# A change to a kernel

A Trainium2 kernel in raw Bass. Each change is traced through the code before it is run; then its result is given, and at the end why.

## The inputs

From the reference program:

~~~python
kernel_name = 'mk_prb_d4_jaxref_r8_578ae8'
~~~

The reference program's inputs, by name, type and shape:

~~~text
L0_attn_x: float32 [8, 512, 128]
L0_attn_Wq: float32 [128, 128]
L0_attn_bq: float32 [128]
L0_attn_Wk: float32 [128, 128]
L0_attn_bk: float32 [128]
L0_attn_Wv: float32 [128, 128]
L0_attn_bv: float32 [128]
L0_attn_temperature: float32 [16, 1, 1]
L0_ffn_w_gate: int32 [384, 128]
L0_ffn_w_up: int32 [384, 128]
L0_ffn_w_down: int32 [128, 384]
L1_attn_Wq: float32 [128, 128]
L1_attn_bq: float32 [128]
L1_attn_Wk: float32 [128, 128]
L1_attn_bk: float32 [128]
L1_attn_Wv: float32 [128, 128]
L1_attn_bv: float32 [128]
L1_attn_Wo: float32 [128, 128]
L1_attn_bo: float32 [128]
L1_ffn_r1_w: float32 [64, 134]
L1_ffn_r1_b: float32 [64]
L1_ffn_r2_w: float32 [32, 64]
L1_ffn_w_up: float32 [32, 512, 128]
L1_ffn_w_down: float32 [32, 128, 256]
L1_ffn_a_up: float32 [16, 256, 128]
L1_ffn_a_down: float32 [16, 128, 128]
L2_attn_Wq: float32 [128, 128]
L2_attn_Wk: float32 [128, 128]
L2_attn_Wv: float32 [128, 128]
L2_attn_Wm1: float32 [32, 128]
L2_attn_bm1: float32 [32]
L2_attn_Wm2: float32 [16, 32]
L2_attn_bm2: float32 [16]
L2_attn_Wproj: float32 [128, 128]
L2_attn_Wfc: float32 [512, 128]
L2_attn_Wcp: float32 [128, 512]
L2_ffn_w_g: float32 [8, 128]
L2_ffn_c_fc: float32 [8, 128, 512]
L2_ffn_c_proj: float32 [8, 512, 128]
L3_attn_Wq: float32 [128, 128]
L3_attn_Wk: float32 [128, 128]
L3_attn_Wv: float32 [128, 128]
L3_attn_Wb: float32 [128, 4]
L3_attn_conv_q_w: float32 [128, 4]
L3_attn_conv_k_w: float32 [128, 4]
L3_attn_conv_v_w: float32 [128, 4]
L3_attn_ms_w3: float32 [128, 3]
L3_attn_ms_w15: float32 [128, 15]
L3_attn_ms_w31: float32 [128, 31]
L3_attn_kernel_mix_w: float32 [96, 32]
L3_attn_channel_mixer_w: float32 [128, 128]
L3_attn_fusion_w1: float32 [140, 256]
L3_attn_fusion_b1: float32 [256]
L3_attn_fusion_w2: float32 [256, 12]
L3_attn_fusion_b2: float32 [12]
L3_attn_o_norm_w: float32 [32]
L3_attn_Wo: float32 [128, 128]
L3_ffn_v_first: float32 [4, 256, 128]
L3_ffn_capital_shares: float32 [3]
L3_ffn_ln1_w: float32 [128]
L3_ffn_ln1_b: float32 [128]
L3_ffn_ln2_w: float32 [128]
L3_ffn_ln2_b: float32 [128]
L3_ffn_Wr: float32 [128, 128]
L3_ffn_Wv: float32 [128, 128]
L3_ffn_Wo: float32 [128, 128]
L3_ffn_Ws: float32 [128, 128]
L3_ffn_K_rwkv: float32 [2, 128, 512]
L3_ffn_V_rwkv: float32 [2, 512, 128]
L3_ffn_conf_rwkv: float32 [2, 128]
L3_ffn_W1: float32 [128, 128]
L3_ffn_W2: float32 [128, 128]
L3_ffn_W3: float32 [128, 128]
L3_ffn_conf_trans: float32 [128]
L3_ffn_w_diff: float32 [128]
L3_ffn_W_aff: float32 [128, 3]
L3_ffn_W_bridge: float32 [128, 128]
~~~

## The kernel

This version passes the check below. Parts that the changes do not touch are left out, as marked.

~~~python
import itertools
from contextlib import ExitStack
import numpy as np
import concourse.bass as bass
from concourse import mybir
F32 = mybir.dt.float32
I32 = mybir.dt.int32
U32 = mybir.dt.uint32
BF16 = mybir.dt.bfloat16
ALU = mybir.AluOpType
ACT = mybir.ActivationFunctionType
AX = mybir.AxisListType
NB, T, C = 8, 512, 128
R = T // 128
# ... lines 15 to 17 left out
EPS = 1e-5
class Core:
    def __init__(self, nc, ctx):
        self.nc, self.ctx, self.sems = nc, ctx, []
    def sb(self, name, shape, dt=F32):
        return self.ctx.enter_context(self.nc.sbuf_tensor(name, shape, dt))
    def ps(self, name, shape, dt=F32):
        return self.ctx.enter_context(self.nc.psum_tensor(name, shape, dt))
    def sem(self, name):
        self.sems.append(self.nc.alloc_semaphore(name))
        return self.sems[-1]
    def recycle_sems(self):
        self.nc.clear_and_free_semaphores(self.sems)
# ... lines 31 to 84 stand in the diff
RIGHT_PART = (0, 1, 0, 2, 0, 1)
def split_parts(v, x, rest, parts):
    v.tensor_copy(parts[0], x)
    v.drain()
    v.tensor_tensor(rest, x, parts[0], ALU.subtract)
    v.drain()
    v.tensor_copy(parts[1], rest)
    v.drain()
    v.tensor_tensor(rest, rest, parts[1], ALU.subtract)
    v.drain()
    return v.tensor_copy(parts[2], rest)
def load_heads(sp, rows, dst, b, half, order, sem):
    for t in range(TERMS):
        sp.dma_start(dst[HD * t:HD * t + HD, 8 * half:8 * half + 8],
                     rows[b, order[t], half].rearrange("(h i) s -> i h s", i=HD)).then_inc(sem, 16)
LEFT_COPIES = ((0, 0, 3), (1, 3, 2), (2, 5, 1))
RIGHT_RUNS = ((0, 0, 3), (0, 3, 2), (0, 5, 1))
def spill_left(sp, rows, parts, sem):
    for part, t, n in LEFT_COPIES:
        sp.dma_start(rows[:, t:t + n], parts[:, part].unsqueeze(1).broadcast_to([128, n, T])).then_inc(sem, 16)
def spill_right(sp, rows, parts, sem):
    for part, t, n in RIGHT_RUNS:
        sp.dma_start(rows[:, t:t + n], parts[:, part:part + n]).then_inc(sem, 16)
def load_rows(eng, rows, dst, sem):
    for x in range(2):
        eng.dma_start(dst[64 * x:64 * x + HD * TERMS],
                      rows.rearrange("(x p d) t s -> x (d t) p s", x=2, d=HD)[x]).then_inc(sem, 16)
def attention0(nc, g, w):
    ctx = ExitStack()
    with ctx:
# ... lines 115 to 118 left out
        with c1:
# ... lines 120 to 132 left out
            with nc.Block() as block:
                @block.sync
                def _(sp):
                    for t, src in ((Wq[:], w["L0_attn_Wq"]), (Wk[:], w["L0_attn_Wk"]), (Wv[:], w["L0_attn_Wv"]),
                                   (bkv[:, 0], w["L0_attn_bk"].unsqueeze(0).broadcast_to([128, C])),
                                   (bkv[:, 1], w["L0_attn_bv"].unsqueeze(0).broadcast_to([128, C])),
                                   (bq[:], w["L0_attn_bq"].unsqueeze(1)),
                                   (temp[:], w["L0_temp_rows"])):
                        sp.dma_start(t, src).then_inc(S["loaded"], 16)
# ... lines 142 to 162 left out
                def _(pe):
                    pe.wait_ge(S["loaded"], 7 * 16)
                    with pe.Fori(0, NB // 2) as i:
                        for s in range(2):
                            pe.wait_ge(S["xb_ready"], i * 2 + s + 1)
                            xr = xb[:, s].rearrange("c (p r) -> c r p", r=R)
                            for n, W in enumerate((Wk, Wv)):
                                for r in range(R):
                                    pe.matmul(ps[s][:, n, r * C:(r + 1) * C], xr[:, r], W[:], start=True, stop=True)
                            pe.matmul(ps[s][:, 2], Wq[:], xb[:, s], start=True, stop=True).then_inc(S["projected"], 1)
                @block.scalar
                def _(a):
                    a.wait_ge(S["loaded"], 7 * 16)
                    with a.Fori(0, NB // 2) as i:
                        for s in range(2):
                            b = i * 2 + s
                            a.wait_ge(S["projected"], b + 1)
                            a.activation(QT[:, b], ps[s][:, 2].rearrange("c (p r) -> c r p", r=R), ACT.Identity,
                                         bias=bq[:]).then_inc(S["q_read"], 1)
                @block.vector
                def _(v):
                    v.wait_ge(S["loaded"], 7 * 16)
                    with v.Fori(0, NB // 2) as i:
                        for s in range(2):
# ... lines 187 to 189 left out
                            for n in range(2):
                                m = v.tensor_tensor(KV[:, s, n * T:(n + 1) * T].rearrange("p (r c) -> p r c", r=R),
                                                ps[s][:, n].rearrange("p (r c) -> p r c", r=R),
                                                bkv[:, n].unsqueeze(1).broadcast_to([128, R, C]), ALU.add)
# ... lines 194 to 210 left out
        S = {n: g.sem(f"a0_{n}") for n in (
            "zeroed", "scores_ready", "max_ready", "exp_ready", "scale_ready", "used", "added")}
# ... lines 213 to 224 left out
        with nc.Block() as block:
            @block.sync
            def _(sp):
                def load(b, s):
                    load_rows(sp, rows_k[b], Kh[:, s], rows_sem[s])
                    load_rows(sp, rows_v[b], Vh[:, s], rows_sem[s])
                load(0, 0)
                load(1, 1)
                with sp.Fori(0, NB // 2 - 1) as i:
                    for s in range(2):
                        sp.wait_ge(S["scores_ready"], (i * 2 + s) * NU + NU)
                        load(i * 2 + s + 2, s)
            @block.vector
            def _(v):
                v.memset(QS[:], 0.0)
                v.drain()
                def row_max(b, u):
                    rd, i, r, r1, q = unit(u)
                    v.wait_ge(S["scores_ready"], b * NU + u + 1)
                    v.tensor_reduce(nmax[:, rd % 2, r1, :, q], ps_s[u % 3][:], AX.X, ALU.max,
                                    negate=True).then_inc(S["max_ready"], 1)
                def scale_q(b, rd):
                    i, rr = divmod(rd, 2)
                    v.wait_ge(S["exp_ready"], b * NU + rd * 4 + 4)
                    v.reciprocal(rZ[:, rd % 2], Z[:, rd % 2])
# ... lines 250 to 252 left out
                    v.tensor_tensor(qs, qt, rZ[:, rd % 2].rearrange("c r x q -> c r (x q)").unsqueeze(3).broadcast_to(
# ... lines 254 to 339 left out
            def _(sp):
                for t, n in zip(wi, ("L0_wgT", "L0_wuT", "L0_wdT")):
                    sp.dma_start(t[:], w[n]).then_inc(S["loaded"], 16)
# ... lines 343 to 363 left out
            def _(a):
                with a.Fori(0, NB) as b:
                    for m_ in range(NH):
                        a.wait_ge(S["gu"], b * NH + m_ + 1)
                        if m_:
                            a.wait_ge(S["h"], b * NH + m_)
                        a.activation(sig[:], ps_g[:, m_], ACT.Sigmoid).then_inc(S["sig"], 1)
# ... lines 371 to 384 left out
def attention1(nc, g, w):
# ... lines 386 to 388 left out
    with ctx:
# ... lines 390 to 394 left out
        with c1:
# ... lines 396 to 411 left out
            with nc.Block() as block:
                @block.sync
                def _(sp):
                    for t, src in ((W, w["L1_W"]), (bqk, w["L1_bqk"]),
                                   (bv, w["L1_attn_bv"].unsqueeze(0).broadcast_to([128, C])), (trig, w["rope"])):
                        sp.dma_start(t[:], src).then_inc(S["loaded"], 16)
# ... lines 418 to 427 left out
                def _(pool):
                    pool.sem_inc(S["free"], 2)
                    for s in range(2):
                        pool.tensor_copy(xb[:, s], g.XT[:, s]).then_inc(S["xb_ready"], 1)
                    with pool.Fori(0, NB // 2 - 1) as i:
                        for s in range(2):
                            pool.wait_ge(S["v_done"], i * 2 + s + 1)
                            pool.tensor_copy(xb[:, s], g.XT[:, i * 2 + s + 2]).then_inc(S["xb_ready"], 1)
                        for s in range(2):
                            pool.wait_ge(spilled[s], i * NSP + NSP)
                            pool.sem_inc(S["free"], 1)
# ... lines 439 to 487 left out
        NM = H0 * R // 2
# ... lines 489 to 518 left out
        with nc.Block() as block:
            @block.sync
            def _(sp):
                sp.dma_start(bo[:], w["L1_attn_bo"].unsqueeze(0).broadcast_to([128, C])).then_inc(S["loaded"], 16)
# ... lines 523 to 623 left out
            def _(v):
                def row_max(m, hf, u):
# ... lines 626 to 628 left out
                    v.tensor_reduce(out, ps_f[u % 2][:], AX.X, ALU.max, negate=True).then_inc(S["max_ready"], 1)
                def turn_back(m):
                    v.wait_ge(S["z_turned"], m + 1)
                    v.reciprocal(rZ[:].rearrange("p r z -> p (r z)"), ps_p[:, 0:R * 16]).then_inc(S["rz_ready"], 1)
                def normalise(m, hf):
                    v.wait_ge(S["spread"], m + 1)
                    v.tensor_tensor(OZ[:, hf], OZ[:, hf], ps_p[:], ALU.mult).then_inc(S["out_ready"], 1)
# ... lines 636 to 661 left out
            def _(a):
                def copy_max(m, first=False):
# ... lines 664 to 666 left out
                    a.copy(maxT[:], ps_p[0:NM, 0:128]).then_inc(S["max_copied"], 1)
                def copy_out(m, hf):
                    a.wait_ge(S["used"], (m + 1) * NRD)
                    a.copy(OZ[:, hf], ps_o[:]).then_inc(S["oz_copied"], 1)
                def body(b, s, has_prev, has_next):
                    for hf in range(2):
                        m = b * 2 + hf
                        for u in range(NU):
# ... lines 675 to 678 left out
                            for x in range(2):
# ... lines 680 to 682 left out
                                a.activation(E[:, u % NE, x], ps_s[x][:], ACT.Exp, scale=SCALE
# ... lines 684 to 688 left out
            def _(pe):
# ... lines 690 to 701 left out
                def turn_max(m, hf):
                    pe.wait_ge(S["max_ready"], m * NU + NU)
                    pe.matmul(ps_p[0:NM, 0:128], nmax[:, hf], g.ident[:], start=True, stop=True
# ... lines 705 to 731 left out
                def spread(m):
                    pe.wait_ge(S["rz_wide"], m + 1)
                    for r in range(R):
                        z = pe.matmul(ps_p[:, r * 128:(r + 1) * 128],
                                      rZw[:, r], g.ident[:], start=True, stop=True)
# ... lines 737 to 789 left out
def attention2(nc, g, w):
    NT = C * HD // 128
# ... lines 792 to 794 left out
    with ctx:
# ... lines 796 to 819 left out
        with nc.Block() as block:
            @block.sync
            def _(sp):
                for t, n in ((Wk, "L2_Wk"), (Wv, "L2_Wv"), (Wq, "L2_Wq"), (Wm1, "L2_Wm1"), (bm1, "L2_bm1"),
                             (Wm2, "L2_Wm2"), (bm2, "L2_bm2"), (pick, "L2_pick"), (Wp, "L2_Wp"), (Wfc, "L2_Wfc"),
                             (Wcp, "L2_Wcp")):
                    sp.dma_start(t[:], w[n]).then_inc(S["loaded"], 16)
            @block.tensor
            def _(pe):
                pe.wait_ge(S["loaded"], 11 * 16)
                with pe.Fori(0, NB) as b:
# ... lines 831 to 859 left out
                    for r in range(R):
                        m = pe.transpose(ps_t[:, r * 128:(r + 1) * 128], yn[:, r], g.ident[:])
# ... lines 862 to 875 left out
            def _(a):
                with a.Fori(0, NB) as b:
                    a.wait_ge(S["hid_done"], b + 1)
                    a.activation(hid[:], ps_t[0:32, :], ACT.Relu, bias=bm1[:]).then_inc(S["hid_ready"], 1)
                    for t in range(NT):
# ... lines 881 to 885 left out
                        a.activation(keep[:, t % 2], gate[:, t % 2], ACT.Identity, scale=-1.0, bias=1.0
                                     ).then_inc(S["gate_ready"], 1)
                    a.wait_ge(S["summed"], b * NT + NT)
                    a.copy(yT[:], ps_y[:]).then_inc(S["yT_ready"], 1)
                    a.wait_ge(S["ms_ready"], b + 1)
                    a.activation(rms[:], ms[:], ACT.Sqrt).then_inc(S["rms_ready"], 1)
                    a.wait_ge(S["yn_turned"], b + 1)
                    a.copy(ynT[:].rearrange("c (p r) -> c r p", r=R), ps_t[:].rearrange("c (r p) -> c r p", r=R)
# ... lines 894 to 900 left out
            def _(v):
                with v.Fori(0, NB) as b:
# ... lines 903 to 921 left out
                    v.tensor_reduce(ms[:], yn[:], AX.X, ALU.add)
# ... lines 923 to 925 left out
                    v.reciprocal(ms[:], rms[:])
                    v.drain()
                    v.tensor_tensor(yn[:], y[:], ms[:].unsqueeze(2).broadcast_to([128, R, C]), ALU.mult
# ... lines 929 to 935 left out
def top_two(v, P, hits, tops, rev, eq, rest, q):
    shape = list(P.shape)
    def bc(t):
        return t.unsqueeze(2).broadcast_to(shape)
    src = P
    for n in range(2):
        v.tensor_reduce(tops[n], src, AX.X, ALU.max)
        v.drain()
        v.tensor_tensor(eq, src, bc(tops[n]), ALU.is_equal)
        v.drain()
        v.tensor_tensor(eq, eq, rev.unsqueeze(1).broadcast_to(shape), ALU.mult)
        v.drain()
        v.tensor_reduce(q, eq, AX.X, ALU.max)
        v.drain()
        v.tensor_tensor(hits[n], eq, bc(q), ALU.is_equal)
        v.drain()
        if n == 0:
            v.scalar_tensor_tensor(rest, hits[0], -1e30, P, ALU.mult, ALU.add)
            v.drain()
            src = rest
# ... lines 956 to 964 left out
    v.tensor_scalar(f, slot, 0.0, 1.0e6, ALU.is_equal, ALU.mult)
    v.drain()
    v.tensor_tensor(f, f, slot, ALU.add)
    v.drain()
    v.tensor_scalar(f, f, -1.0, None, ALU.add)
    v.drain()
    v.tensor_copy(idx_put, f)
    v.drain()
def dispatch(nc, g, tag, slots, n_slots, idx_put):
    put = g.sem(f"{tag}_put")
# ... lines 975 to 980 stand in the diff
                        slots, bass.IndirectOffsetOnAxis(ap=idx_put[n][:, t:t + 1], axis=0),
                        g.XN[:, t // R, t % R, :], None, bounds_check=n_slots - 1, oob_is_err=False).then_inc(put, 16)
            pool.wait_ge(put, 16 * 2 * NB * R)
def combine(nc, g, tag, outs, idx_get, weight):
    ctx = ExitStack()
    with ctx:
        k = Core(nc, ctx)
        Y = k.sb(f"{tag}_got", [128, 2, NB * R, C])
        got = [g.sem(f"{tag}_got{b}") for b in range(NB)]
        with nc.Block() as block:
            @block.gpsimd
            def _(pool):
                for t in range(NB * R):
                    for n in range(2):
                        pool.indirect_dma_start(
                            Y[:, n, t, :], None, outs,
                            bass.IndirectOffsetOnAxis(ap=idx_get[n][:, t:t + 1], axis=0)).then_inc(got[t // R], 16)
            @block.vector
            def _(v):
                for b in range(NB):
                    v.wait_ge(got[b], 16 * 2 * R)
                    for n in range(2):
                        for r in range(R):
                            t = b * R + r
                            v.scalar_tensor_tensor(g.X[:, b, r, :], Y[:, n, t, :], weight[n][:, t:t + 1],
                                                   g.X[:, b, r, :], ALU.mult, ALU.add)
                        v.drain()
def turn_rows(nc, g, tag, src, dst, E):
    ctx = ExitStack()
    with ctx:
        k = Core(nc, ctx)
        one = k.sb(f"{tag}_one", [128, R, E])
        ps = k.ps(f"{tag}_turned", [128, T])
        staged, turned, read = (g.sem(f"{tag}_{n}") for n in ("staged", "turned", "read"))
        with nc.Block() as block:
            @block.vector
            def _(v):
                with v.Fori(0, NB) as b:
                    v.tensor_copy(one[:], src[:, b]).then_inc(staged, 1)
                    v.drain()
                    v.wait_ge(turned, b + 1)
            @block.tensor
            def _(pe):
                with pe.Fori(0, NB) as b:
                    pe.wait_ge(staged, b + 1)
                    for r in range(R):
                        m = pe.matmul(ps[0:E, r * 128:(r + 1) * 128], one[:, r], g.ident[:], start=True, stop=True)
                    m.then_inc(turned, 1)
                    pe.wait_ge(read, b + 1)
            @block.scalar
            def _(a):
                with a.Fori(0, NB) as b:
                    a.wait_ge(turned, b + 1)
                    a.copy(dst[:, b].rearrange("e (p r) -> e r p", r=R),
                           ps[0:E, :].rearrange("e (r p) -> e r p", r=R)).then_inc(read, 1)
def ffn1(nc, g, w):
    NE, CAP = 32, int(1.25 * NTOK / 32)
    NS = NE * CAP
    HALF = CAP // 2
    ctx = ExitStack()
    with ctx:
        k = Core(nc, ctx)
        NT = NB * R
        P = k.sb("f1_P", [128, NT, NE])
# ... lines 1045 to 1051 left out
        xn = g.XN[:].rearrange("p b r c -> p (b r) c")
        def bc(t, shape):
            return t.unsqueeze(2).broadcast_to(shape)
        c1 = ExitStack()
        with c1:
# ... lines 1057 to 1059 left out
            stats = k1.sb("f1_stats", [128, NT, 6])
# ... lines 1061 to 1067 left out
            with nc.Block() as block:
                @block.sync
                def _(sp):
                    for t, n in ((r1a, "L1_r1a"), (r1b, "L1_r1b"), (b1, "L1_b1"), (r2, "L1_r2"), (rev, "rev32")):
                        sp.dma_start(t[:], w[n]).then_inc(S["loaded"], 16)
                @block.vector
                def _(v):
                    def col(n):
                        return stats[:, :, n:n + 1].rearrange("p t o -> p (t o)")
                    v.tensor_reduce(q[:], xn, AX.X, ALU.add)
                    v.tensor_reduce(col(2), xn, AX.X, ALU.min)
                    v.tensor_reduce(col(3), xn, AX.X, ALU.max)
                    v.tensor_tensor(tmp[:], xn, xn, ALU.mult)
                    v.drain()
                    v.tensor_reduce(col(4), tmp[:], AX.X, ALU.add)
                    v.tensor_scalar(col(0), q[:], 1.0 / C, None, ALU.mult)
                    v.drain()
                    v.tensor_tensor(tmp[:], xn, bc(col(0), [128, NT, C]), ALU.subtract)
# ... lines 1086 to 1088 left out
                    v.tensor_reduce(q[:], tmp[:], AX.X, ALU.add)
# ... lines 1090 to 1095 left out
                    v.tensor_reduce(q[:], tmp[:], AX.X, ALU.add)
# ... lines 1097 to 1100 left out
                    with v.Fori(0, NB) as b:
                        v.tensor_copy(stb[:], stats[:].rearrange("p (b r) s -> p b r s", r=R)[:, b]
# ... lines 1103 to 1107 left out
                def _(a):
                    a.wait_ge(S["sums"], 1)
                    for n in (1, 4):
                        c = stats[:, :, n:n + 1].rearrange("p t o -> p (t o)")
                        a.activation(c, c, ACT.Sqrt).then_inc(S["roots"], 1)
                    with a.Fori(0, NB) as b:
                        a.wait_ge(S["turned"], b + 1)
                        a.copy(stT[:].rearrange("s (p r) -> s r p", r=R), ps_t[0:6, :].rearrange("s (r p) -> s r p", r=R)
# ... lines 1116 to 1119 left out
                def _(pe):
                    pe.wait_ge(S["loaded"], 5 * 16)
                    with pe.Fori(0, NB) as b:
                        pe.wait_ge(S["staged"], b + 1)
                        for r in range(R):
                            m = pe.matmul(ps_t[0:6, r * 128:(r + 1) * 128], stb[:, r], g.ident[:], start=True, stop=True)
# ... lines 1126 to 1137 left out
        with c2:
# ... lines 1139 to 1142 left out
            with nc.Block() as block:
                @block.vector
                def _(v):
                    v.tensor_reduce(q[:], P[:], AX.X, ALU.max)
                    v.drain()
                    v.tensor_tensor(P[:], P[:], bc(q[:], SH), ALU.subtract).then_inc(sub, 1)
                    v.wait_ge(ex, 1)
                    v.tensor_reduce(sum4[:], P[:].rearrange("p t (n l) -> p t l n", l=4), AX.X, ALU.add)
                    v.drain()
                    v.tensor_reduce(sum2[:], sum4[:].rearrange("p t (m l) -> p t m l", l=2), AX.X, ALU.add)
                    v.drain()
                    v.tensor_reduce(q[:], sum2[:], AX.X, ALU.add)
                    v.drain()
                    v.reciprocal(tops[0][:], q[:])
                    v.drain()
                    v.tensor_tensor(P[:], P[:], bc(tops[0][:], SH), ALU.mult)
# ... lines 1159 to 1165 left out
                    v.reciprocal(q[:], slot[0][:])
# ... lines 1167 to 1170 left out
                def _(a):
                    a.wait_ge(sub, 1)
                    a.activation(P[:], P[:], ACT.Exp).then_inc(ex, 1)
        c3 = ExitStack()
        with c3:
# ... lines 1176 to 1190 left out
            with nc.Block() as block:
                @block.sync
                def _(sp):
                    for p in range(NQ):
                        sp.dma_start(SQ[32 * p:32 * p + 32], ST[:, 2 * p:2 * p + 2].rearrange("e b t -> e (b t)")
                                     ).then_inc(S["spread"], 16)
                    for t, n in ((fold, "fold"), (before, "before"), (base, "L1_base")):
                        sp.dma_start(t[:], w[n]).then_inc(S["spread"], 16)
                @block.vector
                def _(v):
# ... lines 1201 to 1226 left out
                    v.tensor_tensor(need[:], need[:], ps_c[:, 2:3], ALU.subtract)
# ... lines 1228 to 1245 left out
                    for n in range(2):
                        v.tensor_tensor(hits[n][:], hits[n][:], Dt, ALU.mult)
                        v.drain()
                        v.tensor_reduce(slot[n][:], hits[n][:], AX.X, ALU.add)
# ... lines 1250 to 1252 left out
                def _(pe):
# ... lines 1254 to 1262 left out
                    for bq in range(2):
                        for r in range(R):
                            m = pe.matmul(ps_d[:, bq, r],
                                          D[:].rearrange("e (b p r) -> e b r p", b=2, r=R)[:, bq, r], g.ident[:],
                                          start=True, stop=True)
                    m.then_inc(S["D_turned"], 1)
        dispatch(nc, g, "f1", g.slots1, NS, idx_put)
        c4 = ExitStack()
        with c4:
# ... lines 1272 to 1287 left out
            with nc.Block() as block:
                @block.sync
                def _(sp):
                    rows = g.slots1.rearrange("(e p two) c -> e p two c", p=HALF, two=2)
                    def load(e, s):
                        sp.dma_start(xe[:, s], rows[e]).then_inc(loaded[s], 16)
# ... lines 1294 to 1357 left out
                def _(pool):
                    out_rows = g.outs1.rearrange("(e p two) c -> e p two c", p=HALF, two=2)
                    pool.sem_inc(S["free"], 2)
                    with pool.Fori(0, NE // 2) as i:
                        for s in range(2):
                            pool.wait_ge(S["y_ready"], i * 2 + s + 1)
                            pool.dma_start(out_rows[i * 2 + s], ye[:, s]).then_inc(stored[s], 16)
                        for s in range(2):
                            pool.wait_ge(stored[s], i * 16 + 16)
                            pool.sem_inc(S["free"], 1)
        combine(nc, g, "f1", g.outs1, idx_get, tops)
def ffn2(nc, g, w):
    NE, CAP = 8, int(1.25 * NTOK * 2 / 8)
    NT = NB * R
    KE = 2 * NE
    ctx = ExitStack()
    with ctx:
# ... lines 1375 to 1385 left out
        with c1:
# ... lines 1387 to 1391 left out
            with nc.Block() as block:
                @block.sync
                def _(sp):
                    sp.dma_start(wg[:], w["L2_wg"]).then_inc(S["loaded"], 16)
                    sp.dma_start(rev[:], w["rev32"][:, 32 - NE:32]).then_inc(S["loaded"], 16)
                @block.vector
                def _(v):
# ... lines 1399 to 1405 left out
                    v.tensor_tensor(q[:], tops[1][:], tops[0][:], ALU.subtract).then_inc(S["gap_ready"], 1)
# ... lines 1407 to 1415 left out
                def _(a):
                    a.wait_ge(S["gap_ready"], 1)
                    a.activation(q[:], q[:], ACT.Exp).then_inc(S["exp_ready"], 1)
                @block.tensor
                def _(pe):
                    pe.wait_ge(S["loaded"], 32)
                    with pe.Fori(0, NB) as b:
                        pe.wait_ge(S["xb_ready"], b + 1)
                        for r in range(R):
                            m = pe.matmul(ps_l[:, r], xb[:].rearrange("c (p r) -> c r p", r=R)[:, r], wg[:],
                                          start=True, stop=True)
                        m.then_inc(S["logits"], 1)
        c3 = ExitStack()
        with c3:
            k3 = Core(nc, c3)
            HT = k3.sb("f2_HT", [KE, NB, T])
# ... lines 1432 to 1438 left out
            flat = HT[:].rearrange("e b t -> e (b t)")
            with nc.Block() as block:
                @block.sync
                def _(sp):
                    sp.dma_start(after[:], w["L2_after"]).then_inc(S["loaded"], 16)
                    sp.dma_start(base[:], w["L2_base"]).then_inc(S["loaded"], 16)
                @block.vector
                def _(v):
# ... lines 1447 to 1457 left out
                    v.scalar_tensor_tensor(flat, pre[:], base[:], valid[:], ALU.add, ALU.mult).then_inc(S["D_ready"], 1)
# ... lines 1459 to 1464 left out
                def _(pe):
                    pe.wait_ge(S["loaded"], 32)
                    pe.wait_ge(S["total_ready"], 1)
                    pe.matmul(ps_c[:], after[:], total[:], start=True, stop=True).then_inc(S["off_ready"], 1)
                    pe.wait_ge(S["D_ready"], 1)
                    for t in range(NT):
                        m = pe.matmul(ps_d[:, t], HT[:].rearrange("e b (p r) -> e b r p", r=R)[:, t // R, t % R],
                                      g.ident[0:KE, 0:KE], start=True, stop=True)
                    m.then_inc(S["D_turned"], 1)
# ... lines 1474 to 1501 left out
                def _(sp):
                    def load(t, s):
                        sp.dma_start(xe[:, s].rearrange("p h c -> p (h c)"), in_rows[t]).then_inc(xl[s], 16)
                    load(0, 0)
                    load(1, 1)
                    with sp.Fori(0, NI - 1) as i:
                        for t in range(TI):
                            sp.wait_ge(S["x_turned"], i * TI + t + 1)
                            load(i * TI + t + 2, t % 2)
                    for t in range(TI - 2):
                        sp.wait_ge(S["x_turned"], (NI - 1) * TI + t + 1)
                        load((NI - 1) * TI + t + 2, t % 2)
# ... lines 1514 to 1570 left out
                def _(v):
                    with v.Fori(0, NI) as i:
                        for t in range(TI + 1):
                            if t < TI:
                                v.wait_ge(S["x_turned"], i * TI + t + 1)
                                v.tensor_copy(xT[:, t % 2], ps_x[:, t % 2, 0:TS]).then_inc(S["xT_ready"], 1)
                            if t:
                                v.wait_ge(S["r_ready"], i * TI + t)
                                v.tensor_tensor(hd[:, (t - 1) % 2], hr[:, (t - 1) % 2], hr[:, (t - 1) % 2], ALU.mult
                                                ).then_inc(S["h_ready"], 1)
# ... lines 1581 to 1595 left out
def ffn3(nc, g, w):
    NT = NB * R
    NF = 4
    ctx = ExitStack()
    with ctx:
        k = Core(nc, ctx)
        SG = k.sb("f3_SG", [C, NB, T])
        HT = k.sb("f3_HT", [C, NB, T])
# ... lines 1604 to 1607 left out
            def _(sp):
                sp.dma_start(ln_cols[:], w["L3_ln"]).then_inc(loaded_ln, 16)
                sp.wait_ge(loaded_ln, 16)
        c1 = ExitStack()
        with c1:
            k1 = Core(nc, c1)
            rows = k1.sb("f3_rows", [128, NB, R, C])
# ... lines 1615 to 1620 left out
            with nc.Block() as block:
                @block.sync
                def _(sp):
                    sp.dma_start(W[:], w["L3_mix"]).then_inc(S["loaded"], 16)
# ... lines 1625 to 1641 left out
                def _(a):
                    with a.Fori(0, NB) as b:
                        a.wait_ge(S["rvs_done"], b + 1)
                        a.activation(rg[:], ps_r[:], ACT.Sigmoid).then_inc(S["r_ready"], 1)
                        a.copy(st[:], ps_s[:]).then_inc(S["st_ready"], 1)
                        a.wait_ge(S["s2_done"], b + 1)
                        a.activation(SG[:, b], ps_2[:], ACT.Sigmoid).then_inc(S["sg_ready"], 1)
                        a.wait_ge(S["o_done"], b + 1)
                @block.vector
                def _(v):
                    with v.Fori(0, NB) as b:
                        v.wait_ge(S["r_ready"], b + 1)
                        v.tensor_tensor(pr[:], rg[:], ps_v[:], ALU.mult).then_inc(S["p_ready"], 1)
                        v.wait_ge(S["o_done"], b + 1)
                        v.tensor_tensor(g.XN[:, b], g.XN[:, b], ps_o[:].rearrange("p (r c) -> p r c", r=R), ALU.add)
                        v.drain()
                        v.tensor_tensor(g.X[:, b], g.X[:, b], g.XN[:, b], ALU.add)
                        v.drain()
            layer_norm(nc, g, "3b", g.XN, rows, HT, scale=ln_cols[:, 2:3], bias=ln_cols[:, 3:4])
        c2 = ExitStack()
        with c2:
# ... lines 1663 to 1681 left out
            with nc.Block() as block:
                @block.sync
                def _(sp):
                    for t, src in ((bidw, w["L3_bidw"]), (cap, w["L3_ffn_capital_shares"].unsqueeze(0).broadcast_to([128, 3])),
                                   (rev, w["rev32"][:, 29:32]), (K, w["L3_K"]), (V, w["L3_V"]), (W, w["L3_W13"])):
                        sp.dma_start(t[:], src).then_inc(S["loaded"], 16)
# ... lines 1688 to 1718 left out
                def _(a):
                    with a.Fori(0, NB) as b:
                        a.wait_ge(S["bids_ready"], b + 1)
                        a.activation(conf[:], bids[:, :, 0:4], ACT.Sigmoid).then_inc(S["conf_ready"], 1)
                        for n in range(2 * NF):
                            a.wait_ge(S["h_done"], b * 8 + n + 1)
                            a.activation(hr[:, n], ps_h[n % 3][:], ACT.Relu).then_inc(S["relu_ready"], 1)
# ... lines 1726 to 1769 left out
def attention3(nc, g, w):
# ... lines 1771 to 1774 left out
    NM = NB * NC * H
    ctx = ExitStack()
    with ctx:
# ... lines 1778 to 1782 left out
        mats = nc.dram_tensor("a3_mats", (NB * NC, CH, H, CH), F32, kind="Internal").ap()
        invs = nc.dram_tensor("a3_invs", (NB, H, NC, CH, CH), F32, kind="Internal").ap()
        c1 = ExitStack()
        with c1:
# ... lines 1787 to 1803 left out
            with nc.Block() as block:
                @block.sync
                def _(sp):
                    for t, n in ((W, "L3_Wqkvb"), (cw, "L3_cw"), (low, "L3_low"), (hm, "L3_hm"), (ones_h, "L3_ones_h")):
                        sp.dma_start(t[:], w[n]).then_inc(S["loaded"], 16)
                    with sp.Fori(0, NB) as b:
                        sp.wait_ge(S["k_ready"], b + 1)
                        for n, src in (("q", y[:, 0]), ("k", y[:, 1]), ("vb", vb[:]), ("kb", kb[:])):
                            sp.dma_start(spill[n][b], src).then_inc(spilled[0], 16)
# ... lines 1813 to 1835 left out
                def _(a):
                    with a.Fori(0, NB) as b:
                        for n in range(3):
                            a.wait_ge(S["proj_done"], b * 4 + n + 1)
                            a.copy(pre[:, n, 3:3 + T], ps_p[n][:]).then_inc(S["pre_ready"], 1)
# ... lines 1841 to 1846 left out
                        a.activation(nrm[:], ps_n[:], ACT.Sqrt, bias=small[:]).then_inc(S["roots_ready"], 1)
# ... lines 1848 to 1890 left out
                def _(pool):
                    pool.sem_inc(S["free"], 1)
                    with pool.Fori(0, NB) as b:
                        pool.wait_ge(spilled[0], b * 64 + 64)
                        pool.wait_ge(spilled[1], b * 16 + 16)
                        pool.sem_inc(S["free"], 1)
        c2 = ExitStack()
        with c2:
            k2 = Core(nc, c2)
            NG = NM // 128
# ... lines 1901 to 1905 left out
            with nc.Block() as block:
                @block.sync
                def _(sp):
                    src = mats.rearrange("(g b n) c h e -> g b h n c e", g=NG, b=2)
                    for t in range(NG):
                        for b in range(2):
                            for h in range(H):
                                p0 = b * 64 + h * 16
                                sp.dma_start(M[p0:p0 + 16, t], src[t, b, h]).then_inc(S["loaded"], 16)
# ... lines 1915 to 1919 left out
                    sp.wait_ge(S["stored"], NG * 16)
                @block.vector
                def _(v):
                    v.wait_ge(S["loaded"], (NG * 8 + 1) * 16)
                    for i in range(1, CH):
                        pv = prod[:, 0:NG * i * i].rearrange("p (t e j) -> p t e j", e=i, j=i)
                        uv = upd[:, 0:NG * i].rearrange("p (t e) -> p t e", e=i)
                        v.tensor_tensor(pv, M[:, :, i, 0:i].unsqueeze(2).broadcast_to([128, NG, i, i]),
                                        M[:, :, 0:i, 0:i].rearrange("p t j e -> p t e j"), ALU.mult)
                        v.drain()
                        v.tensor_reduce(uv, pv, AX.X, ALU.add)
# ... lines 1931 to 1933 left out
                    v.tensor_tensor(M[:].rearrange("p t c e -> p t (c e)"), M[:].rearrange("p t c e -> p t (c e)"),
                                    eye[:].rearrange("p c e -> p (c e)").unsqueeze(1).broadcast_to([128, NG, CH * CH]),
                                    ALU.add).then_inc(S["solved"], 1)
        c3 = ExitStack()
        with c3:
# ... lines 1939 to 1957 left out
            with nc.Block() as block:
# ... lines 1959 to 1980 left out
                def _(v):
                    v.wait_ge(S["const"], 16)
                    with v.Fori(0, NB) as b:
# ... lines 1984 to 1989 left out
                        for n, src in (("invT", invT), ("kbs", kbs), ("q", q), ("k", kk), ("ks", ks)):
                            for h in range(H):
                                m = v.tensor_scalar(big[n][:, :, 32 * h:32 * h + 32],
                                                    src[:].rearrange("p (n c) -> p n c", c=CH), hm[:, h:h + 1], None,
# ... lines 1994 to 1998 left out
                        for grp in range(4):
                            v.wait_ge(S["l_done"], b * 4 + grp + 1)
                            v.tensor_tensor(big["al"][:, 4 * grp:4 * grp + 4], ps_l[grp % 2][:],
                                            incl[:].unsqueeze(1).broadcast_to([128, 4, 128]), ALU.mult
                                            ).then_inc(S["l_read"], 1)
                        v.drain()
                        for n in range(NC):
                            if n:
                                v.wait_ge(S["wS_done"], b * (NC - 1) + n)
                                v.tensor_tensor(u2[:, n], u[:, n], ps_c[:, n], ALU.subtract).then_inc(S["u2_ready"], 1)
# ... lines 2009 to 2020 left out
                def _(a):
                    with a.Fori(0, NB) as b:
                        for grp in range(4):
                            a.wait_ge(S["w_done"], b * 4 + grp + 1)
                            a.copy(big["wT"][:, 4 * grp:4 * grp + 4], ps_w[grp % 2][:]).then_inc(S["w_read"], 1)
                        a.wait_ge(S["o_done"], b + 1)
# ... lines 2027 to 2061 left out
        with c4:
# ... lines 2063 to 2087 left out
            with nc.Block() as block:
                @block.sync
                def _(sp):
                    for t, n in ((MKT, "L3_MKT"), (CM, "L3_attn_channel_mixer_w"), (taps, "L3_taps"), (W1, "L3_W1"),
                                 (b1, "L3_b1"), (W2, "L3_W2"), (b2, "L3_b2"), (nw, "L3_nw"), (Wo, "L3_attn_Wo")):
                        sp.dma_start(t[:], w[n]).then_inc(S["loaded"], 16)
                    with sp.Fori(0, NB) as b:
                        sp.wait_ge(S["free"], b + 1)
                        sp.dma_start(br[:, 1], spill["o"][b]).then_inc(S["delta_loaded"], 16)
                @block.tensor
                def _(pe):
# ... lines 2099 to 2109 left out
                    def gates(b):
                        for c in range(2):
                            cs = slice(c * 128, (c + 1) * 128)
                            pe.matmul(ps_h[:, c], W1[:, 0, cs], g.XT[:, b], start=True, stop=False)
                        pe.wait_ge(S["ab_ready"], b + 1)
                        for c in range(2):
                            cs = slice(c * 128, (c + 1) * 128)
# ... lines 2117 to 2146 left out
                def _(a):
                    with a.Fori(0, NB) as b:
                        a.wait_ge(S["br_ready"], b + 1)
                        a.activation(ab[:], br[:], ACT.Abs, scale=1.0 / D).then_inc(S["ab_ready"], 1)
# ... lines 2151 to 2157 left out
                        a.activation(o2[:], ps_s[:], ACT.Sqrt, scale=1.0 / D, bias=eps[:]).then_inc(S["root_ready"], 1)
                        a.wait_ge(S["o_ready"], b + 1)
                @block.vector
                def _(v):
# ... lines 2162 to 2179 left out
                    with v.Fori(0, NB) as b:
# ... lines 2181 to 2192 left out
                        v.tensor_tensor(lg[:], lg[:], mx[:].unsqueeze(1).broadcast_to([C, 3, T]), ALU.subtract
# ... lines 2194 to 2202 left out
                        v.reciprocal(lg[:, 0], mx[:])
# ... lines 2204 to 2208 left out
                        v.reciprocal(mx[:], o2[:])
# ... lines 2210 to 2216 left out
def build(nc, w, out):
    ctx = ExitStack()
    with ctx:
        g = Core(nc, ctx)
        g.X = g.sb("X", [128, NB, R, C])
        g.XN = g.sb("XN", [128, NB, R, C])
        g.XT = g.sb("XT", [C, NB, T])
        g.ident = g.sb("ident", [128, 128])
        g.slots1 = nc.dram_tensor("slots1", (5120, C), F32, kind="Internal").ap()
        g.outs1 = nc.dram_tensor("outs1", (5120, C), F32, kind="Internal").ap()
# ... lines 2227 to 2232 stand in the diff
        with nc.Block() as block:
            @block.vector
            def _(v):
# ... lines 2236 to 2251 stand in the diff
            "f0": lambda: ffn0(nc, g, w),
            "ln1": lambda: layer_norm(nc, g, "1", g.X, g.XN, g.XT),
            "a1": lambda: attention1(nc, g, w),
            "f1": lambda: ffn1(nc, g, w),
            "ln2": lambda: layer_norm(nc, g, "2", g.X, g.XN, g.XT),
            "f2": lambda: ffn2(nc, g, w),
            "ln3": lambda: layer_norm(nc, g, "3", g.X, g.XN, g.XT),
            "a3": lambda: attention3(nc, g, w),
            "f3": lambda: ffn3(nc, g, w),
            "a2": lambda: attention2(nc, g, w),
        }
        for s in STAGES:
            g.recycle_sems()
            run[s]()
        stored = g.sem("stored")
# ... lines 2267 to 2272 stand in the diff
    a = {n: np.ascontiguousarray(v) for n, v in inputs.items()}
    f = np.float32
    a["identity"] = np.eye(128, dtype=f)
    a["L0_temp_rows"] = np.repeat(a["L0_attn_temperature"].reshape(H0, 1), HD, axis=0)
    a["L0_wgT"] = a["L0_ffn_w_gate"].T
    a["L0_wuT"] = a["L0_ffn_w_up"].T
    a["L0_wdT"] = a["L0_ffn_w_down"].T.reshape(3, 128, C).transpose(1, 0, 2).reshape(128, 3 * C)
    swap = np.arange(C) ^ 1
    q, k_ = a["L1_attn_Wq"].T, a["L1_attn_Wk"].T
    a["L1_W"] = np.stack([q, q[:, swap], k_, k_[:, swap], a["L1_attn_Wv"].T], axis=1)
    bq, bk = a["L1_attn_bq"], a["L1_attn_bk"]
    a["L1_bqk"] = np.stack([bq, bq[swap], bk, bk[swap]], axis=1)
    wo = np.zeros((4, 2, 32, C), f)
# ... lines 2286 to 2288 left out
    pick = np.zeros((4, 32, 4, 4), f)
# ... lines 2290 to 2344 left out
    mkt = np.zeros((3, C, C), f)
# ... lines 2346 to 2359 left out
def kernel(**inputs):
# ... lines 2361 to 2364 left out
    w = {n: nc.dram_tensor(f"in_{n}", v.shape, mybir.dt.from_np(v.dtype), kind="ExternalInput").ap()
# ... lines 2366 to 2370 left out
~~~

## The check

Each version is built for the chip and then run in the instruction-level simulator with its race detector on. The run must end, and the outputs must be finite and agree with the reference within bounds. A version can fail by a data race, a semaphore race, a deadlock, NaN or inf, wrong values, a read of memory that it has not written, or a refusal by the build. The simulator fills memory that was never written with NaN and refuses most reads of bytes that still belong to an earlier tile.

## Change 1, to the kernel above

~~~diff
--- before.py
+++ after.py
@@ -31,54 +31,71 @@
         self.nc.all_engine_barrier()
         self.sems = []
 def layer_norm(nc, g, tag, src, dst, dst_T, scale=1.0, bias=None):
+    NG = 4
+    GB = NB // NG
+    GT = GB * R
     ctx = ExitStack()
     with ctx:
         k = Core(nc, ctx)
-        square = k.sb(f"ln{tag}_square", [128, NB * R, C])
-        mean = k.sb(f"ln{tag}_mean", [128, NB * R])
-        rstd = k.sb(f"ln{tag}_rstd", [128, NB * R])
-        ps = k.ps(f"ln{tag}_ps", [128, 2, T])
+        stats = k.sb(f"ln{tag}_stats", [128, NB * R // 2, 2, 3])
+        var, std, rstd = (k.sb(f"ln{tag}_{n}", [128, NB * R // 2, 2]) for n in ("var", "std", "rstd"))
+        ps = k.ps(f"ln{tag}_ps", [128, 3, T])
         var_ready, std_ready, xn_ready, turned, copied = (g.sem(f"ln{tag}_{n}") for n in (
             "var_ready", "std_ready", "xn_ready", "turned", "copied"))
-        X = src[:].rearrange("p b r c -> p (b r) c")
-        XN = dst[:].rearrange("p b r c -> p (b r) c")
-        def bc(v):
-            return v[:].unsqueeze(2).broadcast_to([128, NB * R, C])
+        X = src[:].rearrange("p b (q s) c -> p (b q) s c", s=2)
+        XN = dst[:].rearrange("p b (q s) c -> p (b q) s c", s=2)
         with nc.Block() as block:
             @block.vector
             def _(v):
-                v.tensor_reduce(mean[:], X, AX.X, ALU.add)
-                v.drain()
-                v.tensor_scalar(mean[:], mean[:], 1.0 / C, None, ALU.mult)
-                v.drain()
-                v.tensor_tensor(XN, X, bc(mean), ALU.subtract)
-                v.drain()
-                v.tensor_tensor(square[:], XN, XN, ALU.mult)
-                v.drain()
-                v.tensor_reduce(rstd[:], square[:], AX.X, ALU.add)
-                v.drain()
-                v.tensor_scalar(rstd[:], rstd[:], 1.0 / C, EPS, ALU.mult, ALU.add).then_inc(var_ready, 1)
-                v.wait_ge(std_ready, 1)
-                v.reciprocal(mean[:], rstd[:])
-                v.drain()
-                v.tensor_tensor(XN, XN, bc(mean), ALU.mult).then_inc(xn_ready, 1)
+                def statistics(i):
+                    pairs = slice(i * GT // 2, (i + 1) * GT // 2)
+                    for n in range(pairs.start, pairs.stop):
+                        v.bn_stats(stats[:, n].rearrange("p s k -> p (s k)"), X[:, n].rearrange("p s c -> p c s"))
+                    v.drain()
+                    v.tensor_scalar(var[:, pairs], stats[:, pairs, :, 2:3].rearrange("p n s o -> p n (s o)"),
+                                    1.0 / C, EPS, ALU.mult, ALU.add).then_inc(var_ready, 1)
+                def normalise(i):
+                    pairs = slice(i * GT // 2, (i + 1) * GT // 2)
+                    v.wait_ge(std_ready, i + 1)
+                    v.reciprocal(rstd[:, pairs], std[:, pairs])
+                    v.drain()
+                    for n in range(pairs.start, pairs.stop):
+                        for s in range(2):
+                            m = v.tensor_scalar(XN[:, n, s], X[:, n, s], stats[:, n, s, 1:2], rstd[:, n, s:s + 1],
+                                                ALU.subtract, ALU.mult)
+                        if n % 2:
+                            m.then_inc(xn_ready, 1)
+                statistics(0)
+                for i in range(1, NG):
+                    statistics(i)
+                    normalise(i - 1)
+                normalise(NG - 1)
             @block.scalar
             def _(a):
-                a.wait_ge(var_ready, 1)
-                a.activation(rstd[:], rstd[:], ACT.Sqrt).then_inc(std_ready, 1)
-                for b in range(NB):
+                def root(i):
+                    pairs = slice(i * GT // 2, (i + 1) * GT // 2)
+                    a.wait_ge(var_ready, i + 1)
+                    a.activation(std[:, pairs], var[:, pairs], ACT.Sqrt).then_inc(std_ready, 1)
+                def copy(b):
                     a.wait_ge(turned, b + 1)
                     a.activation(dst_T[:, b].rearrange("c (p r) -> c r p", r=R),
-                                 ps[:, b % 2].rearrange("c (r p) -> c r p", r=R), ACT.Identity, scale=scale,
+                                 ps[:, b % 3].rearrange("c (r p) -> c r p", r=R), ACT.Identity, scale=scale,
                                  bias=0.0 if bias is None else bias).then_inc(copied, 1)
+                root(0)
+                root(1)
+                for i in range(NG):
+                    if i + 2 < NG:
+                        root(i + 2)
+                    for b in range(i * GB, (i + 1) * GB):
+                        copy(b)
             @block.tensor
             def _(pe):
-                pe.wait_ge(xn_ready, 1)
                 for b in range(NB):
-                    if b >= 2:
-                        pe.wait_ge(copied, b - 1)
+                    pe.wait_ge(xn_ready, b + 1)
+                    if b >= 3:
+                        pe.wait_ge(copied, b - 2)
                     for r in range(R):
-                        m = pe.transpose(ps[:, b % 2, r * 128:(r + 1) * 128], dst[:, b, r, :], g.ident[:])
+                        m = pe.transpose(ps[:, b % 3, r * 128:(r + 1) * 128], dst[:, b, r, :], g.ident[:])
                     m.then_inc(turned, 1)
 TERMS = 6
 LEFT_PART = (0, 0, 1, 0, 2, 1)
@@ -975,6 +992,7 @@
     with nc.Block() as block:
         @block.gpsimd
         def _(pool):
+            pool.wait_ge(g.slots_zeroed, 16 * 12)
             for t in range(NB * R):
                 for n in range(2):
                     pool.indirect_dma_start(
@@ -2227,6 +2245,7 @@
         g.slots2 = nc.dram_tensor("slots2", (10240, C), F32, kind="Internal").ap()
         g.outs2 = nc.dram_tensor("outs2", (10240, C), F32, kind="Internal").ap()
         zeroed = g.sem("zeroed")
+        g.slots_zeroed = nc.alloc_semaphore("slots_zeroed")
         zeros = g.sb("zeros", [128, 1280])
         loaded = g.sem("loaded")
         x_rows = "b (p r) c -> p b (r c)"
@@ -2236,16 +2255,17 @@
                 v.memset(zeros[:], 0.0).then_inc(zeroed, 1)
             @block.sync
             def _(sp):
-                sp.wait_ge(zeroed, 1)
-                for rows in (g.slots1, g.slots2):
-                    flat = rows.rearrange("(p n) c -> p (n c)", p=128)
-                    for i in range(flat.shape[1] // 1280):
-                        sp.dma_start(flat[:, i * 1280:(i + 1) * 1280], zeros[:]).then_inc(zeroed, 16)
-                sp.wait_ge(zeroed, 1 + 16 * 12)
                 sp.dma_start(g.X[:].rearrange("p b r c -> p b (r c)"),
                              w["L0_attn_x"].rearrange(x_rows, r=R)).then_inc(loaded, 16)
                 sp.dma_start(g.ident[:], w["identity"]).then_inc(loaded, 16)
                 sp.wait_ge(loaded, 32)
+            @block.scalar
+            def _(a):
+                a.wait_ge(zeroed, 1)
+                for rows in (g.slots1, g.slots2):
+                    flat = rows.rearrange("(p n) c -> p (n c)", p=128)
+                    for i in range(flat.shape[1] // 1280):
+                        a.dma_start(flat[:, i * 1280:(i + 1) * 1280], zeros[:]).then_inc(g.slots_zeroed, 16)
         run = {
             "ln0": lambda: layer_norm(nc, g, "0", g.X, g.XN, g.XT),
             "a0": lambda: attention0(nc, g, w),
@@ -2267,6 +2287,7 @@
         with nc.Block() as block:
             @block.sync
             def _(sp):
+                sp.wait_ge(g.slots_zeroed, 16 * 12)
                 sp.dma_start(out.rearrange(x_rows, r=R), g.X[:].rearrange("p b r c -> p b (r c)")).then_inc(stored, 16)
                 sp.wait_ge(stored, 16)
 def layout(inputs):
~~~

### Trace

1. Diff in order.
- `layer_norm`: `square` and `mean` go. `stats` [128,16,2,3] and `var`, `std`, `rstd` [128,16,2] come in, and `ps` grows from 2 to 3 banks of T=512 fp32. `NG=4`, `GB=2`, `GT=8`, with views over pairs of rows.
- Vector: `bn_stats` per pair, then `normalise` per group. Semaphores `var_ready`, `std_ready` (4 each) and `xn_ready` (8).
- Scalar: `root(i)` interleaved with `copy(b)`, bank `b % 3`.
- Tensor: wait on `xn_ready` per batch and on `copied` at `b - 2`.
- `dispatch`: Pool waits for `g.slots_zeroed` at 192.
- `build`: new semaphore `slots_zeroed` outside `g.sems`. The zero-fill DMAs move from sync to scalar and their wait leaves the block.
- Last block: sync waits for 192 before storing.

2. Views. `src` is [128,8,4,128], with b step 512 and row step 128. `(q s)` with s=2 gives q step 256, s step 128. Merging (b q) holds because 2*256 = 512, so the shape is [128,16,2,128]. Pair n covers batch n // 2, rows 2*(n % 2) and the next one. `XN[:, n, s]` therefore names the same bytes as `dst[:, b, r, :]` with r = 2*(n%2)+s. The indices agree.

3. Does `bn_stats` give one set of statistics per row? The input is `X[:, n].rearrange("p s c -> p c s")`, 256 elements streamed with s innermost, so even stream positions are row s=0 and odd ones row s=1. The output of six values is read as [2][3], with index 1 used as mean and index 2 multiplied by `1.0 / C`. That is right if each triple is count, mean and count times variance, each count being 128 = C. The Trainium skill does not say how this instruction lays out its result. The split into even and odd triples is the instruction's usual form, and the code agrees with it throughout. The remaining doubt is whether the 3-D input is taken as one stream; six output elements per partition fit only that reading.

4. Shapes in `statistics(i)`: `pairs` is 0..4, 4..8, 8..12, 12..16. `stats[:, pairs, :, 2:3]` is [128,4,2,1]; folding the size-1 dim gives [128,4,2], equal to `var[:, pairs]`. EPS is added after the 1/C factor, as before. A `v.drain()` stands between the `bn_stats` group and its reader.

5. `normalise(i)`: `std` comes from scalar behind `v.wait_ge(std_ready, i + 1)`. The reciprocal is drained before `rstd[:, n, s:s + 1]` serves as pointer scalar; the Vector engine page of the Trainium skill warns that such a read without a barrier is stale, and the drain is present. `stats[:, n, s, 1:2]` was drained in its own `statistics` call. Both scalars are fp32 and [128,1], which satisfies the shared-dtype rule. All operands start at partition 0. The value is (x - mean) * rstd, the former formula.

6. Can an early group's write of `XN` damage a later read of `X`? The printed calls have src `g.X`, dst `g.XN`, or src `g.XN`, dst `rows`: different tensors. Even in place, group i touches only pairs whose statistics are done.

7. `xn_ready`: the increment sits on the s=1 op of odd n. n=1 gives 1 (batch 0: pairs 0 and 1), n=3 gives 2, n=7 gives 4, n=15 gives 8. Tensor at b waits for b+1, so batch b has all four rows. Earlier ops of the batch precede the incrementing one on the strict FIFO Vector queue.

8. Deadlock over the roots? Vector runs stat0, stat1, norm0, stat2, norm1, stat3, norm2, norm3. Scalar runs root0, root1, root2, copy0, copy1, root3, copy2 and onward. norm0 needs root0, which needs stat0: met. root2 needs stat2, behind norm0 only. root3 needs stat3, behind norm1, which needs root1: met. copy0 needs `turned` 1, from `xn_ready` 1 in norm0. Vector has no direct wait on tensor or on a copy; norm3 needs root3, which stands behind copy0 and copy1, and these need only `xn_ready` 1 and 2 from norm0, so no cycle closes.

9. PSUM slots. b=0,1,2 take banks 0,1,2 unwaited. b=3 waits `copied >= 1` and rewrites bank 0 after copy(0). b=5 waits for 3 and reuses bank 2 after copy(2). b=7 waits for 5 and reuses bank 1 after copy(4). Each bank is 2 KiB, so a reader and writer at once sit in different banks.

10. Bank total. The tightest visible place is `"3b"`, called inside `c1` of `ffn3` with `ps_r`, `ps_s`, `ps_v`, `ps_2`, `ps_o` still allocated. Their declarations are left out. If each is one bank, 5 + 3 = 8, exactly the eight banks. Nothing printed names a sixth. SBUF shrinks, as `square` alone held 16 KiB per partition.

11. Zero fill. slots1 flattened is [128,5120], 4 pieces; slots2 is [128,10240], 8 pieces; 12*16 = 192 matches both waits. Scalar waits `zeroed >= 1`, so the memset is complete before the source is read. `zeros` comes from `g.sb` and lives to the end, and no printed line rewrites it. A scalar-issued plain fp32 DMA is legal.

12. Who touches the slots before 192? The writers are the indirect DMAs in `dispatch`, on Pool after `pool.wait_ge(g.slots_zeroed, 16 * 12)`. The full count means every fill has landed, because only 12 increments of 16 exist. Readers such as `rows` in `ffn1` come after the dispatch block. `f2` needs slots2; if it goes through `dispatch` it waits too, and f1's wait already covered all twelve on the earlier Pool path.

13. Does `recycle_sems` clear a semaphore in flight? It passes `self.sems`, and `slots_zeroed` is made by `nc.alloc_semaphore` directly, so it is neither cleared nor freed. Whether the clear spans ids between list members is not printed; the call takes a list of semaphores. `zeroed` now receives only the memset's increment, waited for inside the block. `loaded` is still waited to 32.

14. Removed waits: sync's `zeroed` waits guarded only the fills. The `X` and `ident` loads do not depend on them, and `sp.wait_ge(loaded, 32)` still holds the block. The last sync wait covers fills if STAGES omits a dispatch.

15. Weighing. The riskiest new accesses are the `bn_stats` stream and the eight-bank total at `"3b"`. The first is matched by the `(p s k)` output of six and the drain after it; the second fits on the names visible. Fills left in flight are closed by Pool's wait for 192. No race, cycle or unwritten read was found, so the forecast is a pass.

Verdict before the run: it passes the check (chance of passing: 83 in 100).

### Result

The version passed the check. It also gave the right result on a Trainium2 chip.

## Why change 1 passed

A near version was refused by the build:

~~~text
AssertionError: ran out of PSUM while allocating tensor ln3b_ps (dt.float32[128, 4, 512])
  line 2280, in <lambda>: "f3": lambda: ffn3(nc, g, w),
  line 1678, in ffn3: layer_norm(nc, g, "3b", g.XN, rows, HT, scale=ln_cols[:, 2:3], bias=ln_cols[:, 3:4])
  line 42, in layer_norm: ps = k.ps(f"ln{tag}_ps", [128, 4, T])
  line 25, in ps: return self.ctx.enter_context(self.nc.psum_tensor(name, shape, dt))
~~~

From that version to this one:

~~~diff
--- before.py
+++ after.py
@@ -40,5 +40,5 @@
         stats = k.sb(f"ln{tag}_stats", [128, NB * R // 2, 2, 3])
         var, std, rstd = (k.sb(f"ln{tag}_{n}", [128, NB * R // 2, 2]) for n in ("var", "std", "rstd"))
-        ps = k.ps(f"ln{tag}_ps", [128, 4, T])
+        ps = k.ps(f"ln{tag}_ps", [128, 3, T])
         var_ready, std_ready, xn_ready, turned, copied = (g.sem(f"ln{tag}_{n}") for n in (
             "var_ready", "std_ready", "xn_ready", "turned", "copied"))
@@ -80,5 +80,5 @@
                     a.wait_ge(turned, b + 1)
                     a.activation(dst_T[:, b].rearrange("c (p r) -> c r p", r=R),
-                                 ps[:, b % 4].rearrange("c (r p) -> c r p", r=R), ACT.Identity, scale=scale,
+                                 ps[:, b % 3].rearrange("c (r p) -> c r p", r=R), ACT.Identity, scale=scale,
                                  bias=0.0 if bias is None else bias).then_inc(copied, 1)
                 root(0)
@@ -93,8 +93,8 @@
                 for b in range(NB):
                     pe.wait_ge(xn_ready, b + 1)
-                    if b >= 4:
-                        pe.wait_ge(copied, b - 3)
+                    if b >= 3:
+                        pe.wait_ge(copied, b - 2)
                     for r in range(R):
-                        m = pe.transpose(ps[:, b % 4, r * 128:(r + 1) * 128], dst[:, b, r, :], g.ident[:])
+                        m = pe.transpose(ps[:, b % 3, r * 128:(r + 1) * 128], dst[:, b, r, :], g.ident[:])
                     m.then_inc(turned, 1)
 TERMS = 6
@@ -2288,4 +2288,5 @@
             @block.sync
             def _(sp):
+                sp.wait_ge(g.slots_zeroed, 16 * 12)
                 sp.dma_start(out.rearrange(x_rows, r=R), g.X[:].rearrange("p b r c -> p b (r c)")).then_inc(stored, 16)
                 sp.wait_ge(stored, 16)
~~~

The change was most likely to break on PSUM space. `layer_norm` now asks for `[128, 3, T]`. With T = 512 fp32 each slot is one 2 KiB bank, so `ps` takes 3 of the 8 banks. Its tightest printed caller is `ffn3`, which calls it as `"3b"` inside `c1`, where `ps_r`, `ps_s`, `ps_v`, `ps_2` and `ps_o` are in use. Their declarations are left out. Five single banks is the likely reading, since 5 + 3 = 8 builds and 5 + 4 = 9 does not.

The near version asked for four slots, and the build answered `ran out of PSUM while allocating tensor ln3b_ps (dt.float32[128, 4, 512])`. The line that keeps this right is `ps = k.ps(f"ln{tag}_ps", [128, 3, T])`. The deciding rule is eight banks per partition, from the PSUM page of the Trainium skill; the message shows that the fourth slot exceeds what is free.

The ring had to shrink everywhere together. Both engines use `b % 3`, and tensor waits `copied` at `b - 2` from b = 3. Batch 3 rewrites bank 0 only after copy 0, and batch 7 rewrites bank 1 only after copy 4, when `copied` is 5. Keeping the old wait `b - 3` with three slots would let batch 4 rewrite bank 1 when only copy 0 is known to be done (not run).

The trace in hindsight. The forecast was right. Step 10 decided it: it counted five names plus three slots as exactly eight banks, and the near version's refusal at four slots agrees. That step rested on left-out declarations, taken as one bank each; the two builds together support this but do not print it. Step 9's ring arithmetic recounts correctly. Step 3 rested partly on a guess about how `bn_stats` lays out its two triples; the correct values in the simulator and on the chip settle that. Step 13's open question, whether `recycle_sems` touches `slots_zeroed`, did no harm in this run.

To carry over. When a shared helper gains PSUM slots, add its banks to those still allocated at its most crowded call site against the eight per partition. Then check that the modulus in writer and reader and the offset of the reuse wait all match the new slot count.
